# A change to a kernel

A Trainium2 kernel in raw Bass. Each change is traced through the code before it is run; then its result is given, and at the end why.

## The inputs

From the reference program:

~~~python
kernel_name = 'mk_early_fusion_d2_tok_img256_r4_790c99'
~~~

The reference program's inputs, by name, type and shape:

~~~text
x: float32 [64, 64, 64, 4]
txt: float32 [64, 32, 64]
L0_tok_W: float32 [128, 4]
L0_tok_b: float32 [128]
L0_attn_Win: float32 [64, 64]
L0_attn_bin_: float32 [64]
L0_attn_Wout: float32 [64, 64]
L0_attn_bout: float32 [64]
L0_attn_A: float32 [4, 64, 64]
L0_attn_Bm: float32 [4, 64, 64]
L0_attn_Cm: float32 [4, 64, 64]
L0_attn_Dm: float32 [4, 64, 64]
L0_ffn_gate_w: float32 [64, 16]
L0_ffn_gate_b: float32 [16]
L0_ffn_w1: float32 [16, 64, 128]
L0_ffn_b1: float32 [16, 128]
L0_ffn_w2: float32 [16, 128, 64]
L0_ffn_b2: float32 [16, 64]
L0_ffn_gamma: float32 [64]
L0_ffn_beta: float32 [64]
L1_attn_Wq: float32 [64, 512]
L1_attn_bq: float32 [512]
L1_attn_Wk: float32 [64, 512]
L1_attn_bk: float32 [512]
L1_attn_Wv: float32 [64, 512]
L1_attn_bv: float32 [512]
L1_attn_Wu: float32 [512, 64]
L1_attn_bu: float32 [64]
L1_ffn_U_i: float32 [64, 64]
L1_ffn_V_i: float32 [64, 64]
L1_ffn_b_i: float32 [64]
L1_ffn_U_f: float32 [64, 64]
L1_ffn_V_f: float32 [64, 64]
L1_ffn_b_f: float32 [64]
L1_ffn_U_c: float32 [64, 64]
L1_ffn_V_c: float32 [64, 64]
L1_ffn_b_c: float32 [64]
L1_ffn_U_o: float32 [64, 64]
L1_ffn_V_o: float32 [64, 64]
L1_ffn_b_o: float32 [64]
~~~

## The kernel

This version passes the check below. Parts that the changes do not touch are left out, as marked.

~~~python
from contextlib import ExitStack
import concourse.bass as bass
from concourse import mybir
F32 = mybir.dt.float32
F32R = mybir.dt.float32r
BF16 = mybir.dt.bfloat16
ALU = mybir.AluOpType
ACT = mybir.ActivationFunctionType
AX_X = mybir.AxisListType.X
def early_fusion(nc, x, txt, tok_W, tok_b, Win, bin_, Wout, bout, A, Bm, Cm, Dm,
                 gate_w, gate_b, w1, b1, w2, b2, gamma, beta,
                 Wq, bq, Wk, bk, Wv, bv, Wu, bu,
                 U_i, V_i, b_i, U_c, V_c, b_c, U_o, V_o, b_o, out):
    NB, TX, D, NF = x.shape
    TT = txt.shape[1]
    T = TX + TT
    NM = T // 2
    NK = NM // 2
    TOK = T * NB
    L = A.shape[0]
    HD = tok_W.shape[0]
    E, _, F = w1.shape
    NH = Wq.shape[1] // D
    NP = NH // 2
# ... lines 25 to 27 left out
    NC = NM // CH
    KC = 4
    NJ = NK // KC
    QM = 4
    NQ = NM // QM
    GB = 4
# ... lines 34 to 36 left out
    with ExitStack() as ctx:
        def sb(name, shape, dt=F32):
            return ctx.enter_context(nc.sbuf_tensor(name, shape, dt))
# ... lines 40 to 42 left out
        X = sb("X", [128, NM, D])
        UT = sb("UT", [128, NK, 2, D])
        UF = sb("UF", [128, NK, 128])
        Y1 = sb("Y1", [128, NM * D])
        Y2 = sb("Y2", [128, NM * D])
        XC = sb("XC", [128, NM * D])
        BIG = sb("BIG", [128, 32 * D * NF])
        XS = sb("XS", [128, TOK], F32R)
        ident = sb("ident", [128, 128])
        identb = sb("identb", [128, 128], BF16)
# ... lines 53 to 67 left out
        WQKh = sb("WQKh", [128, 2, NH * D], F32R)
        WQKl = sb("WQKl", [128, 2, NH * D], F32R)
        WB = sb("WB", [128, L, WBW + 1])
        scr = sb("scr", [128, 1])
# ... lines 72 to 81 stand in the diff
        w2s = sb("w2s", [F, E, D])
# ... lines 83 to 89 stand in the diff
        XSg = sb("XSg", [128, 2, GB, T], F32R)
        mask = sb("mask", [T, NP, T], BF16)
        valid = sb("valid", [T, 1])
        Wvs = sb("Wvs", [D, NH * D])
# ... lines 94 to 99 left out
        am = sb("am", [T, 4, 4, NH])
# ... lines 101 to 104 left out
        sems = {}
        def S(name):
            if name not in sems:
# ... lines 108 to 116 stand in the diff
        Rb = Y2[:, 0:2048].rearrange("p (a c) -> p a c", a=4)
        Hb = XC[:, 0:2048].rearrange("p (a c) -> p a c", a=4)
        XF = BIG[0:D + 1, 0:TOK]
        CW = 1024
        Xcen, Xsqr, Xnrm = [t[:, 0:512].rearrange("p (m d) -> p m d", d=D) for t in (XC, Y2, Y1)]
        AO = BIG[:, 0:TOK]
        QK = [t.rearrange("p (a c) -> p a c", a=2 * NP) for t in (UT[:, :, :, :].rearrange("p k h d -> p (k h d)"),
                                                                  UF[:, :, :].rearrange("p k c -> p (k c)"))]
        Pb = Y1[0:T, 0:4 * NH * T].rearrange("p (n a h j) -> p n a h j", n=4, a=2, h=NP)
        XT = XC[0:T, NP * GB * T:NP * GB * T + 2 * GB * D].rearrange("p (n b d) -> p n b d", n=2, b=GB)
        PT = Y2[0:T, 0:2 * NH * T].rearrange("p (n a c) -> p n a c", n=2, a=2)
# ... lines 128 to 137 left out
        Ynrm = Y1[:, 1024:1536].rearrange("p (m d) -> p m d", d=D)
# ... lines 139 to 187 left out
        def ln_pool(pool, p, dst, order=range(NC)):
            for i, c in enumerate(order):
# ... lines 190 to 194 left out
                pool.tensor_tensor(dst(c), XC[:, c * 512:c * 512 + 512].rearrange("p (a d) -> p a d", d=D),
                                   st[:, 3, sc].unsqueeze(2).to_broadcast([128, CH, D]), ALU.mult).then_inc(S("ln_o"), 1)
# ... lines 197 to 200 left out
        def ln_part(r):
            return slice(r * CH, (r + 1) * CH)
# ... lines 203 to 208 left out
        def bank4(b):
            return PS[:, b, :].rearrange("p (k c) -> p k c", k=KC)
        def grant(eng, name, n):
            for _ in range(n):
# ... lines 213 to 218 stand in the diff
                if c >= 2:
                    pe.wait_ge(S("xs_l"), 2 * (c - 1))
                for k in range(4):
                    last = pe.transpose(PS[:, 4 + c % 2, k * 128:k * 128 + 128],
                                        X[:, c * CH + 2 * k:c * CH + 2 * k + 2, :].rearrange("p m d -> p (m d)"), ident[:, :])
                last.then_inc(S("xs_tp"), 1)
                if c:
                    after(c - 1)
            after(NC - 1)
        def xs_act(act, after):
# ... lines 229 to 247 stand in the diff
        def att_loop(eng, step):
            for k in range(8):
                step(0, k, first=True)
            with eng.Fori(1, NB // 8 - 1) as i:
                for k in range(8):
                    step(i, k)
            for k in range(8):
                step(NB // 8 - 1, k, last=True)
            for k in range(DRAIN):
                step(NB // 8, k, drain=True)
        block = ctx.enter_context(nc.Block())
        @block.sync
        def _(sp):
            sp.dma_start(wtok[:, 0:NF], tok_W).then_inc(S("ld_tok"), 16)
            sp.dma_start(wtok[:, NF:NF + 1], tok_b.rearrange("(p a) -> p a", a=1)).then_inc(S("ld_tok"), 16)
            xv = x.rearrange("b (m s) i f -> s b m (i f)", s=2)
            for c in XFOLD:
                for s in range(2):
                    sp.dma_start(Xr[64 * s:64 * s + 64, c * CH:(c + 1) * CH, :],
                                 xv[s, :, c * CH:(c + 1) * CH, :]).then_inc(S("ld_x%d" % c), 16)
            tv = txt.rearrange("b (m s) d -> s b m d", s=2)
            for s in range(2):
                sp.dma_start(H[64 * s:64 * s + 64, TX // 2:NM, :], tv[s]).then_inc(S("ld_txt"), 16)
            sp.wait_ge(S("bds0"), 1)
            for s in range(2):
                r = slice(64 * s, 64 * s + 64)
                sp.dma_start(bds[r, 0, r], Win).then_inc(S("ld_bd"), 16)
                sp.dma_start(bds[r, 1:L + 1, r], Dm.rearrange("l o i -> o l i")).then_inc(S("ld_bd"), 16)
                sp.dma_start(bds[r, L + 1, r], Wout).then_inc(S("ld_bd"), 16)
# ... lines 277 to 283 stand in the diff
                sp.dma_start(WQs[64 * s:64 * s + 64, 1, :], Wk).then_inc(S("ld_w1"), 16)
            sp.dma_start(b1s[:, :], b1).then_inc(S("ld_moe"), 16)
            sp.dma_start(w2s[:, :, :], w2.rearrange("e f h -> f e h")).then_inc(S("ld_moe"), 16)
            for g in range(3):
                sp.dma_start(b2f[E * g:E * g + E, 0, :], b2).then_inc(S("ld_moe"), 16)
            for k in range(2):
                sp.dma_start(bqk[:, k, :], (bq, bk)[k].rearrange("(c p) -> p c", p=128), allow_slow_non_contiguous=True).then_inc(S("ld_at"), 16)
            sp.dma_start(bvs[:, :], bv.rearrange("(c p) -> p c", p=128), allow_slow_non_contiguous=True).then_inc(S("ld_at"), 16)
            sp.dma_start(bus[0:D, 0:1], bu.rearrange("(p a) -> p a", a=1)).then_inc(S("ld_at"), 16)
            sp.dma_start(Wvs[:, :], Wv).then_inc(S("ld_at"), 16)
            sp.dma_start(Wus[:, :, :], Wu.rearrange("(c p) o -> p c o", p=128)).then_inc(S("ld_at"), 16)
            for dst, lo, hi in ((UIO, (U_i, b_i), (U_o, b_o)), (UG, (U_c, b_c), None), (VIO, (V_i, None), (V_o, None)),
                                (VG, (V_c, None), None)):
                for h, (w, b) in enumerate((lo, hi) if hi else (lo,)):
                    sp.dma_start(dst[0:D, 64 * h:64 * h + 64], w).then_inc(S("ld_ls"), 16)
                    if b is not None:
                        sp.dma_start(dst[D:D + 1, 64 * h:64 * h + 64], b.rearrange("(a n) -> a n", a=1)).then_inc(S("ld_ls"), 16)
            for t, v, n in ((gbr, gate_b, E), (gam, gamma, D), (bet, beta, D)):
                sp.dma_start(t[:, :], v.rearrange("(a n) -> a n", a=1).to_broadcast([128, n])).then_inc(S("ld_moe"), 16)
            ov = out.rearrange("b (m s) d -> s b m d", s=2)
            with sp.Fori(0, T // 4) as i:
                sp.wait_ge(S("l_out"), 2 * i + 2)
                for h in range(2):
                    sp.dma_start(ov[h, :, bass.ds(2 * i, 2), :], X[64 * h:64 * h + 64, bass.ds(2 * i, 2), :]).then_inc(S("st"), 16)
            sp.wait_ge(S("st"), 16 * 2 * (T // 4))
        @block.gpsimd
        def _(pool):
            done = {}
            def seq(ins, name):
                done[name] = done.get(name, 0) + 1
                ins.then_inc(S(name), 1)
                pool.wait_ge(S(name), done[name])
            seq(pool.memset(bds[:, :, :], 0.0), "bds0")
            seq(pool.memset(ident[:, :], 0.0), "id0")
            seq(pool.affine_select(out=ident[:, :], in_=ident[:, :], compare_op=ALU.not_equal, fill=1.0,
                               base=0, pattern=[[-1, 128]], channel_multiplier=1), "ident")
            seq(pool.memset(o128[:, :], 1.0 / HD), "cst")
            seq(pool.memset(cD[:, :], 1.0 / D), "cst")
            seq(pool.memset(mhalf[:, :], -0.5), "cst")
            seq(pool.memset(WB[:, :, :], 0.0), "cst")
            seq(pool.memset(lnab[:, :, 0], 1.0 / D), "cst")
            seq(pool.memset(lnab[:, :, 1], EPS), "cst")
            seq(pool.memset(lnab[:, L - 1, 0:1], (1.0 + EPS) / D), "cst")
            seq(pool.memset(lnab[:, L - 1, 1:2], EPS * EPS), "cst")
# ... lines 328 to 335 stand in the diff
                               pattern=[[0, NP], [-1, T]], channel_multiplier=1), "mask")
            seq(pool.affine_select(out=valid[:, :], in_=valid[:, :], compare_op=ALU.is_gt, fill=0.0, base=0,
                               pattern=[[0, 1]], channel_multiplier=1), "mask")
# ... lines 339 to 348 stand in the diff
                seq(pool.tensor_scalar(t, t, f, None, ALU.mult), "wsc")
            pool.wait_ge(S("ld_moe"), 16 * 8)
            seq(pool.memset(b2p[:, :, D:2 * D], 0.0), "b2z")
            for i in range(3):
                seq(pool.tensor_copy(b2p[:, i, 0:D], b2f[:, i % 2, :]), "b2c")
                if i < 2:
                    seq(pool.tensor_tensor(b2f[:, (i + 1) % 2, :], b2f[:, i % 2, :], b2p[:, i, 0:D], ALU.subtract), "b2c")
            pool.wait_ge(S("ln_c"), NC)
            pool.wait_ge(S("ld_bd"), 16 * 8)
            pool.tensor_tensor(H[:, :, :], H[:, :, :], boutr[:, :].unsqueeze(1).to_broadcast([128, NM, D]), ALU.add).then_inc(S("hb"), 1)
            with pool.Fori(0, L) as l:
# ... lines 360 to 363 left out
            pool.tensor_tensor(H[:, :, :], H[:, :, :], bet[:, :].unsqueeze(1).to_broadcast([128, NM, D]), ALU.add).then_inc(S("hb"), 1)
# ... lines 365 to 367 left out
            with pool.Fori(0, NC - 1) as j:
                for r, dst in ((0, Ygam), (1, Ynrm)):
                    power(j, r)
                    pool.wait_ge(S("ln_r"), ln_no(j, r))
                    pool.tensor_tensor(dst, Ycen[:, r, :, :], st[:, 3, ln_part(r)].unsqueeze(2).to_broadcast([128, CH, D]),
                                       ALU.mult).then_inc(S("ln_o"), 1)
                    if r == 0:
                        pool.wait_ge(S("ln_o"), ln_no(j, r))
                        pool.tensor_tensor(dst, dst, gam[:, :].unsqueeze(1).to_broadcast([128, CH, D]), ALU.mult).then_inc(S("f_g"), 1)
# ... lines 377 to 379 left out
            def step(i, k, first=False, last=False, drain=False):
# ... lines 381 to 404 left out
        def _(act):
# ... lines 406 to 415 left out
            for i, c in enumerate(XFOLD):
                act.wait_ge(S("ld_x%d" % c), 32)
                act.activation(H[:, c * CH:(c + 1) * CH, :].rearrange("p m d -> p (m d)"), xcol(c, 0), ACT.Identity,
                               bias=wm[:, NF:NF + 1], scale=wm[:, 0:1]).then_inc(S("tok0"), 1)
# ... lines 420 to 427 left out
            with act.Fori(0, L) as l:
                act.activation(scr[:, :], mhalf[:, 0:1], ACT.Gelu)
                for w in range(NJ + 3):
                    if w < NJ:
# ... lines 432 to 435 left out
                        for a in range(2 * KC):
                            last = act.activation(Y2[:, sl][:, a * D:(a + 1) * D], PS[:, w % 3, a * D:(a + 1) * D], ACT.Gelu,
                                                bias=Cc[:, w * KC + a // 2, a % 2:a % 2 + 1])
# ... lines 439 to 444 left out
                    if 0 <= w - 3 < NJ:
                        j = w - 3
                        act.wait_ge(S("s_tp"), l * NJ + NJ + j + 1)
                        act.activation(UF[:, j * KC:(j + 1) * KC, :], bank4(4 + j % 2), ACT.Copy).then_inc(S("s_uf"), 1)
            ln_act(act, 1)
            def gates_exp(p):
                m = slice(*GPART[p])
                act.wait_ge(S("gchain"), gates_done(p, GEXP))
                act.activation(gs[:, 4, m], gs[:, 3, m], ACT.Exp).then_inc(S("g_exp"), 1)
            xs_act(act, lambda c: gates_exp(0) if c == 4 else None)
            act.wait_ge(S("p_wvt"), 1)
# ... lines 456 to 462 stand in the diff
                act.wait_ge(S("ln_c"), ln_no(j, r))
                act.activation(Ysqr[:, r, :, :], Ycen[:, r, :, :], ACT.Square).then_inc(S("ln_q"), 1)
# ... lines 465 to 496 stand in the diff
                hi_part(NC - 1, a)
            def q_evac(g, par, tile, bank):
                sc, bi = (D ** -0.5, bqk[:, 0, tile:tile + 1]) if tile < NP else (1.0, bqk[:, 1, tile - NP:tile - NP + 1])
                act.wait_ge(S("a_q"), 2 * NP * g + tile + 1)
                act.activation(QK[par][:, tile, :], PS[:, bank, 0:GB * T], ACT.Identity, bias=bi, scale=sc).then_inc(S("q_ev"), 1)
            def step(i, k, first=False, last=False, drain=False):
                B, g, bb = 8 * i + k, 2 * i + k // 4, k % 4
                nextq = not drain and not (last and k >= 4)
                if (bb == 0 and not first) or (drain and k == 3):
# ... lines 506 to 508 left out
                    ps = PS[:, 1, 0:GB * T].rearrange("p (b t) -> p b t", b=GB)
                    act.activation(o[:, :, 1:T], ps[:, :, 1:T], ACT.Identity, bias=bus[:, 1:2]).then_inc(S("o_ev"), 1)
                    act.activation(o[:, :, 0:1], ps[:, :, 0:1], ACT.Identity, bias=bus[:, 0:1]).then_inc(S("o_ev"), 1)
                if bb == 1 and not drain:
# ... lines 513 to 515 left out
                    act.activation(XT[:, (k // 4) % 2, :, :], PS[0:T, 1, 0:GB * D].rearrange("p (b d) -> p b d", d=D), ACT.Copy).then_inc(S("xt_ev"), 1)
# ... lines 517 to 575 left out
        def _(dve):
# ... lines 577 to 591 left out
            for i, c in enumerate(XFOLD):
                dve.wait_ge(S("tok0"), i + 1)
                hc = H[:, c * CH:(c + 1) * CH, :].rearrange("p m d -> p (m d)")
                for f in range(1, NF):
                    if f > 1:
                        dve.wait_ge(S("tokf"), (NF - 1) * i + f - 1)
                    dve.scalar_tensor_tensor(hc, xcol(c, f), wm[:, f:f + 1], hc, ALU.mult, ALU.add).then_inc(S("tokf"), 1)
                krylov(i)
            def ready(c):
                if c in XFOLD:
                    dve.wait_ge(S("tokf"), (NF - 1) * (XFOLD.index(c) + 1))
# ... lines 603 to 614 left out
            for j in range(NJ):
                dve.wait_ge(S("w_mm"), j + 1)
                dve.tensor_tensor(ssm_cols(UT, j).rearrange("p (a d) -> p a d", d=D),
                                  PS[:, j % 3, :].rearrange("p (a d) -> p a d", d=D),
# ... lines 619 to 630 stand in the diff
                for s in range(2):
                    dve.tensor_copy(Cc[64 * s:64 * s + 64, :, :], cps[:, :, :, s]).then_inc(S("s_cc"), 1)
                dve.wait_ge(S("s_cc"), 2 * l + 2)
                def back(j):
                    n = l * NJ + j + 1
                    sj = slice(j * KC * 2, (j + 1) * KC * 2)
                    dve.wait_ge(S("s_q"), n)
                    dve.tensor_reduce(st[:, 2, sj], Y2[:, j * 512:j * 512 + 512].rearrange("p (a d) -> p a d", d=D),
                                      AX_X, ALU.add).then_inc(S("s_v0"), 1)
                    dve.wait_ge(S("s_v0"), n)
                    dve.tensor_scalar(st[:, 2, sj], st[:, 2, sj], lnab[:, bass.ds(l, 1), 0], lnab[:, bass.ds(l, 1), 1],
                                      ALU.mult, ALU.add).then_inc(S("s_v"), 1)
                for j in range(NJ):
# ... lines 644 to 648 left out
                    dve.tensor_tensor(y, Y2[:, j * 512:j * 512 + 512], ssm_cols(UT, j), ALU.add).then_inc(S("s_y"), 1)
# ... lines 650 to 652 left out
                    dve.tensor_reduce(st[:, 0, sj], y3, AX_X, ALU.add).then_inc(S("s_s"), 1)
                    dve.wait_ge(S("s_s"), n)
                    dve.scalar_tensor_tensor(XC[:, j * 512:j * 512 + 512].rearrange("p (a d) -> p a d", d=D),
                                             st[:, 0, sj].unsqueeze(2).to_broadcast([128, KC * 2, D]), -1.0 / D, y3,
                                             ALU.mult, ALU.add).then_inc(S("s_c"), 1)
                back(NJ - 1)
            dve.wait_ge(S("hb"), 1)
            for j in range(NJ):
                dve.wait_ge(S("o_mm"), j + 1)
                hv = view_km(H)[:, j * KC:(j + 1) * KC, :, :]
                dve.tensor_tensor(hv, PS[:, j % 3, :].rearrange("p (k h d) -> p k h d", h=2, d=D), hv, ALU.add).then_inc(S("o_h"), 1)
            ln_dve(dve, 1, H, lambda c: dve.wait_ge(S("o_h"), 2 * (c % (NC // 2)) + 2))
            def gate(p, k):
                a, b = GPART[p]
                n = b - a
                def tile(i):
                    return Y1[:, NM * E * i:NM * E * (i + 1)].rearrange("p (m e) -> p m e", e=E)[:, a:b, :]
                def stat(i):
                    return gs[:, i, a:b]
                def spread(i):
# ... lines 673 to 679 stand in the diff
                elif k == GEXP:
                    dve.wait_ge(S("g_exp"), p + 1)
# ... lines 682 to 718 stand in the diff
                op.then_inc(S("gchain"), 1)
            def first_gates(c):
# ... lines 721 to 732 stand in the diff
            dve.tensor_tensor(bus[0:D, 1:2], PS[0:D, 6, NP * D:NP * D + 1], bus[0:D, 0:1], ALU.add).then_inc(S("NPt"), 1)
            def settle(j, k):
                def step(*ks):
# ... lines 736 to 742 stand in the diff
                        dve.tensor_tensor(y, ps, y, ALU.add).then_inc(S("mo_y"), 1)
                    else:
                        dve.wait_ge(S("mo_tp"), 2 * j + q + 1)
                        dve.tensor_tensor(y, ps, X[:, bass.ds(j * CH + q * QM, QM), :], ALU.add).then_inc(S("mo_y"), 1)
                if step(8):
                    dve.wait_ge(S("f_g"), j + 1)
                    h = H[:, bass.ds(j * CH, CH), :]
                    dve.tensor_tensor(h, h, Ygam, ALU.add).then_inc(S("f_h"), 1)
                    dve.wait_ge(S("f_h"), j + 1)
                r = 0 if k < 8 else 1
                src = H[:, bass.ds(j * CH, CH), :] if r else Ysum
                if step(4, 9):
                    if not r:
                        dve.wait_ge(S("mo_y"), 4 * j + 4)
                    dve.tensor_reduce(st[:, 0, ln_part(r)], src, AX_X, ALU.add).then_inc(S("ln_s"), 1)
                if step(5, 10):
                    dve.wait_ge(S("ln_s"), ln_no(j, r))
                    dve.scalar_tensor_tensor(Ycen[:, r, :, :], st[:, 0, ln_part(r)].unsqueeze(2).to_broadcast([128, CH, D]), -1.0 / D,
                                             src, ALU.mult, ALU.add).then_inc(S("ln_c"), 1)
                if step(6, 11):
                    dve.wait_ge(S("ln_q"), ln_no(j, r))
                    dve.tensor_reduce(st[:, 2, ln_part(r)], Ysqr[:, r, :, :], AX_X, ALU.add).then_inc(S("ln_v0"), 1)
                if step(7, 12):
                    dve.wait_ge(S("ln_v0"), ln_no(j, r))
                    dve.tensor_scalar(st[:, 2, ln_part(r)], st[:, 2, ln_part(r)], 1.0 / D, EPS, ALU.mult, ALU.add).then_inc(S("ln_v"), 1)
# ... lines 768 to 776 stand in the diff
                        n = i * 2 * E + qq * E + e
                        dve.wait_ge(S("m_r"), n + 5)
                        dve.wait_ge(S("m_g"), n + 1)
                        dve.wait_ge(S("m_d"), n + 1)
# ... lines 781 to 796 stand in the diff
                    dst = (Ygam, Ynrm)[r]
                    dve.wait_ge(S("ln_r"), ln_no(NC - 1, r))
                    dve.tensor_tensor(dst, Ycen[:, r, :, :], st[:, 3, ln_part(r)].unsqueeze(2).to_broadcast([128, CH, D]),
                                      ALU.mult).then_inc(S("ln_o"), 1)
                    if r == 0:
                        dve.wait_ge(S("ln_o"), ln_no(NC - 1, r))
                        dve.tensor_tensor(dst, dst, gam[:, :].unsqueeze(1).to_broadcast([128, CH, D]), ALU.mult).then_inc(S("f_g"), 1)
            xsb = XS[:, :].rearrange("p (t b) -> p b t", b=NB)
            def step(i, k, first=False, last=False, drain=False):
                B, g, bb = 8 * i + k, 2 * i + k // 4, k % 4
                gp = (k // 4) % 2
                if bb == 2 and not drain and not last:
                    dve.wait_ge(S("a_q"), 2 * NP * g + 2 * NP)
                    dve.wait_ge(S("a_xt"), g + 1)
                    dve.tensor_copy(XSg[:, gp, :, :], xsb[:, bass.ds(GB * g + 2 * GB, GB), :]).then_inc(S("a_st"), 1)
                if has(1, k, first, drain):
                    s1 = am[:, (k - 1) % 4, :, :]
                    dve.wait_ge(S("a_e"), B)
                    dve.tensor_reduce(s1[:, 1, :], Pb[:, (k - 1) % 4, :, :, :].rearrange("p a h j -> p (a h) j"),
                                      AX_X, ALU.add).then_inc(S("a_sm"), 1)
                    dve.wait_ge(S("a_sm"), B)
                    dve.reciprocal(s1[:, 2, :], s1[:, 1, :]).then_inc(S("a_rc"), 1)
                    dve.wait_ge(S("a_rc"), B)
                    dve.tensor_scalar(s1[:, 3, :], s1[:, 2, :], valid[:, 0:1], None, ALU.mult).then_inc(S("a_rv"), 1)
                if drain:
                    return
                ps = PS[0:T, 2 + 2 * (k % 2):4 + 2 * (k % 2), 0:NP * T].rearrange("p a (h j) -> p a h j", h=NP)
# ... lines 824 to 837 left out
            def att_residual(c):
                for a in range(2):
                    for q in (2 * c, 2 * c + 1):
                        ps = PS[:, 4 + q % 4, :].rearrange("p (m a d) -> p m a d", a=2, d=D)
# ... lines 842 to 905 left out
        def _(pe):
# ... lines 907 to 1023 left out
            for j in range(NJ):
# ... lines 1025 to 1028 left out
                    pe.wait_ge(S("o_h"), j - 2)
                for k in range(KC):
                    last = pe.matmul(PS[:, j % 3, k * 128:k * 128 + 128], UF[:, j * KC + k, :], bdt[:, L + 1, :], start=True, stop=True)
# ... lines 1032 to 1043 stand in the diff
            for c in range(NP):
                last = pe.transpose(PS[:, 7, c * D:(c + 1) * D], Wvs[:, c * 128:(c + 1) * 128], ident[0:D, 0:D])
            last.then_inc(S("p_wvt"), 1)
            pe.wait_ge(S("WvT"), 1)
            for c in range(NP):
                for a in range(2):
                    r = slice(64 * a, 64 * a + 64)
                    pe.matmul(PS[r, 6, c * D:(c + 1) * D], WvT[r, c, :], Wus[r, c, :], start=True, stop=True)
            for c in range(NP):
                last = pe.matmul(PS[0:D, 6, NP * D:NP * D + 1], Wus[:, c, :], bvs[:, c:c + 1], start=(c == 0), stop=(c == NP - 1))
# ... lines 1054 to 1128 stand in the diff
                for a in range(2):
                    last = pe.matmul(PS[:, bank, 0:GB * T], W[a][:, tile // NP, (tile % NP) * 128:(tile % NP + 1) * 128],
                                     XSg[:, par, :, :].rearrange("p b t -> p (b t)"), start=(a == 0), stop=(a == 1))
                last.then_inc(S("a_q"), 1)
            def step(i, k, first=False, last=False, drain=False):
                B, g, bb = 8 * i + k, 2 * i + k // 4, k % 4
                gp = (k // 4) % 2
# ... lines 1136 to 1301 left out
~~~

## The check

Each version is built for the chip and then run in the instruction-level simulator with its race detector on. The run must end, and the outputs must be finite and agree with the reference within bounds. A version can fail by a data race, a semaphore race, a deadlock, NaN or inf, wrong values, a read of memory that it has not written, or a refusal by the build. The simulator fills memory that was never written with NaN and refuses most reads of bytes that still belong to an earlier tile.

## Change 1, to the kernel above

~~~diff
--- before.py
+++ after.py
@@ -72,10 +72,8 @@
         lnab = sb("lnab", [128, L, 2])
         Cc = sb("Cc", [128, NK, 2])
         st = sb("st", [128, 4, NM])
-        W1h = sb("W1h", [128, E, F], F32R)
-        W1l = sb("W1l", [128, E, F], F32R)
+        W1f = sb("W1f", [128, E, F])
         GWs = sb("GWs", [128, E])
-        GWhl = sb("GWhl", [128, 2, E], F32R)
         gbr = sb("gbr", [128, E])
         b1s = sb("b1s", [E, F])
         b1T = sb("b1T", [F, E])
@@ -83,7 +81,7 @@
         b2f = sb("b2f", [3 * E, 2, D])
         b2p = sb("b2p", [3 * E, 3, 2 * D], BF16)
         gs = sb("gs", [128, 8, NM])
-        sel = sb("sel", [3 * E, E, F], BF16)
+        sel = sb("sel", [64 + 3 * E, E, F], BF16)
         rev = sb("rev", [128, E])
         gam = sb("gam", [128, D])
         bet = sb("bet", [128, D])
@@ -108,9 +106,10 @@
                 sems[name] = sem(name)
             return sems[name]
         PS = ctx.enter_context(nc.psum_tensor("PS", [128, 8, 512], F32))
-        W1s = Y1[:, 0:E * F].rearrange("p (e f) -> p e f", e=E)
-        WQs = Y1[:, E * F:E * F + 2 * NH * D].rearrange("p (a c) -> p a c", a=2)
-        GPT = UT[:, :, :, :].rearrange("p k h d -> p (k h d)").bitcast(BF16)[:, 0:NM * 3 * E]
+        WQs = Y1[:, 0:2 * NH * D].rearrange("p (a c) -> p a c", a=2)
+        GPX = UT[:, :, :, :].rearrange("p k h d -> p (k h d)").bitcast(BF16)
+        GPT = GPX[:, 0:NM * 3 * E]
+        XD = XS[:, :].bitcast(F32)
         GP = UF[:, :, :].rearrange("p k c -> p (k c)").bitcast(BF16)
         PSb = PS[:, :, :].bitcast(BF16)
         MO = BIG[:, 0:2 * 512]
@@ -213,6 +212,8 @@
                 eng.nop().then_inc(S(name), 1)
         def XSp():
             return XS[:, :].rearrange("p (m a c) -> p m a c", a=2, c=128)
+        def XDp():
+            return XD.rearrange("p (m a c) -> p m a c", a=2, c=128)
         def xs_pe(pe, lnp, after):
             for c in range(NC):
                 pe.wait_ge(S("ln_o"), lnp * NC + c + 1)
@@ -229,19 +230,20 @@
             for c in range(NC):
                 act.wait_ge(S("xs_tp"), c + 1)
                 for a in range(2):
-                    act.activation(XSp()[0:64, 4 * c:4 * c + 4, a, :], bank4(4 + c % 2)[64 * a:64 * a + 64], ACT.Copy).then_inc(S("xs_h"), 1)
+                    act.activation(XDp()[0:64, 4 * c:4 * c + 4, a, :], bank4(4 + c % 2)[64 * a:64 * a + 64], ACT.Copy).then_inc(S("xs_h"), 1)
                 after(c)
         def xs_dve(dve, after):
             for c in range(NC):
                 for a in range(2):
                     dve.wait_ge(S("xs_h"), 2 * c + a + 1)
-                    dve.tensor_tensor(XSp()[64:128, 4 * c:4 * c + 4, a, :], bank4(4 + c % 2)[64 * a:64 * a + 64],
-                                      XSp()[0:64, 4 * c:4 * c + 4, a, :].bitcast(F32), ALU.subtract).then_inc(S("xs_l"), 1)
+                    dve.tensor_copy(XDp()[64:128, 4 * c:4 * c + 4, a, :], bank4(4 + c % 2)[64 * a:64 * a + 64]).then_inc(S("xs_l"), 1)
                 after(c)
         GPART = ((0, 2 * CH), (2 * CH, NM))
-        GOPS, GEXP = 25, 14
+        GOPS, GEXP = 24, 13
         def gates_done(p, k):
             return GOPS * p + k
+        def gate_bank(c):
+            return 2 + c if c < 2 else 7
         def has(d, k, first, drain):
             return not (first and k < d) and not (drain and k >= d)
         DRAIN = 4
@@ -277,7 +279,7 @@
             sp.dma_start(binr[:, :], bin_.rearrange("(a n) -> a n", a=1).to_broadcast([128, D])).then_inc(S("ld_bd"), 16)
             sp.dma_start(boutr[:, :], bout.rearrange("(a n) -> a n", a=1).to_broadcast([128, D])).then_inc(S("ld_bd"), 16)
             for s in range(2):
-                sp.dma_start(W1s[64 * s:64 * s + 64, :, :],
+                sp.dma_start(W1f[64 * s:64 * s + 64, :, :],
                              w1.rearrange("e h f -> h e f")).then_inc(S("ld_w1"), 16)
                 sp.dma_start(GWs[64 * s:64 * s + 64, :], gate_w).then_inc(S("ld_w1"), 16)
                 sp.dma_start(WQs[64 * s:64 * s + 64, 0, :], Wq).then_inc(S("ld_w1"), 16)
@@ -328,8 +330,9 @@
             seq(pool.tensor_copy(identb[:, :], ident[:, :]), "identb")
             seq(pool.memset(sel[:, :, :], 0.0), "sel")
             for g in range(3):
-                seq(pool.affine_select(out=sel[:, :, :], in_=sel[:, :, :], compare_op=ALU.not_equal, fill=1.0,
-                                   base=-E * g, pattern=[[-1, E], [0, F]], channel_multiplier=1), "sel")
+                for r in range(2):
+                    seq(pool.affine_select(out=sel[:, :, :], in_=sel[:, :, :], compare_op=ALU.not_equal, fill=1.0,
+                                       base=-E * g - 64 * r, pattern=[[-1, E], [0, F]], channel_multiplier=1), "sel")
             seq(pool.memset(mask[:, :, :], 0.0), "mask")
             seq(pool.memset(valid[:, :], 1.0), "mask")
             seq(pool.affine_select(out=mask[:, :, :], in_=mask[:, :, :], compare_op=ALU.is_gt, fill=NEG, base=0,
@@ -339,10 +342,8 @@
             for e in range(E):
                 seq(pool.memset(rev[:, e:e + 1], float(E - e)), "rev")
             ln_pool(pool, 0, lambda c: halves(X)[:, c % (NC // 2) * CH:(c % (NC // 2) + 1) * CH, c // (NC // 2), :], order=FOLD)
-            for i, (w, h, lo) in enumerate(((W1s, W1h, W1l), (WQs, WQKh, WQKl), (GWs, GWhl[:, 0, :], GWhl[:, 1, :]))):
-                pool.wait_ge(S("whi"), i + 1)
-                seq(pool.tensor_tensor(lo[:, :, :] if i < 2 else lo, w[:, :, :] if i < 2 else w[:, :],
-                                   (h[:, :, :] if i < 2 else h).bitcast(F32), ALU.subtract), "wlo")
+            pool.wait_ge(S("whi"), 1)
+            seq(pool.tensor_tensor(WQKl[:, :, :], WQs[:, :, :], WQKh[:, :, :].bitcast(F32), ALU.subtract), "wlo")
             pool.wait_ge(S("ld_at"), 16 * 6)
             pool.wait_ge(S("ld_ls"), 16 * 9)
             for t, f in ((bqk[:, 0, :], D ** -0.5), (UIO[:, :], 0.5), (VIO[:, :], 0.25), (VG[:, :], 0.5)):
@@ -456,7 +457,7 @@
             act.activation(WvT[:, :, :], PS[:, 7, 0:NP * D].rearrange("p (c d) -> p c d", d=D), ACT.Copy).then_inc(S("WvT"), 1)
             def gates_out(c):
                 act.wait_ge(S("gp_tp"), c + 1)
-                act.activation(GP[0:3 * E, c * CW:(c + 1) * CW], PSb[0:3 * E, 2 + c % 2, :], ACT.Copy).then_inc(S("gp"), 1)
+                act.activation(GP[0:64 + 3 * E, c * CW:(c + 1) * CW], PSb[0:64 + 3 * E, gate_bank(c), :], ACT.Copy).then_inc(S("gp"), 1)
             for c in range(2):
                 gates_out(c)
             def square(j, r):
@@ -465,32 +466,33 @@
             def hi_part(j, a):
                 if a == 0:
                     act.wait_ge(S("xs_tp"), NC + j + 1)
-                act.activation(XSp()[0:64, bass.ds(4 * j, 4), a, :], bank4(2)[64 * a:64 * a + 64], ACT.Copy).then_inc(S("xs_h"), 1)
+                act.activation(XSp()[0:64, bass.ds(4 * j, 4), a, :], bank4(7)[64 * a:64 * a + 64], ACT.Copy).then_inc(S("xs_h"), 1)
             def experts(i, first=False):
                 for qq in range(2):
                     for e in range(E):
                         n = i * 2 * E + qq * E + e
+                        P = qq * (E // 2) + e // 2
                         act.wait_ge(S("m_z"), n + 1)
                         act.wait_ge(S("m_h"), n + 1)
-                        act.activation(Rb[:, e % 4, :], PS[:, e % 2, :], ACT.Relu, bias=b1T[:, e:e + 1]).then_inc(S("m_r"), 1)
-                        if e == 2 and not (first and qq == 0):
+                        act.activation(Rb[:, e % 4, :], PS[:, e % 4, :], ACT.Relu, bias=b1T[:, e:e + 1]).then_inc(S("m_r"), 1)
+                        if e == 1 and not (first and qq == 0):
                             act.wait_ge(S("m_d"), i * 2 * E + qq * E + 4)
-                            act.activation(MO[:, (1 - qq) * 512:(2 - qq) * 512], PS[:, 7 - qq, :], ACT.Copy).then_inc(S("m_mo"), 1)
+                            act.activation(MO[:, (1 - qq) * 512:(2 - qq) * 512], PS[:, 6, :], ACT.Copy).then_inc(S("m_mo"), 1)
                         if first and (qq, e) == (0, 12):
                             gates_exp(1)
-                        if first and (qq, e) in ((1, 13), (1, 14)):
-                            for c in range(NC - 4 + 2 * (e - 13), NC - 2 + 2 * (e - 13)):
-                                gates_out(c)
-                        if not first:
-                            if (qq, e) in ((0, 11), (1, 4)):
-                                square(i - 1, qq)
-                            if (qq, e) in ((1, 11), (1, 12)):
-                                hi_part(i - 1, e - 11)
+                        if first and P >= 12 and e % 2:
+                            gates_out(P - 10)
+                        if not first and e % 2:
+                            if P in (7, 12):
+                                square(i - 1, (P - 7) // 5)
+                            if P == 14:
+                                hi_part(i - 1, 0)
+                                hi_part(i - 1, 1)
             experts(0, first=True)
             with act.Fori(1, NC) as i:
                 experts(i)
             act.wait_ge(S("m_d"), NQ * E + 4)
-            act.activation(MO[:, 512:1024], PS[:, 7, :], ACT.Copy).then_inc(S("m_mo"), 1)
+            act.activation(MO[:, 512:1024], PS[:, 6, :], ACT.Copy).then_inc(S("m_mo"), 1)
             for r in range(2):
                 square(NC - 1, r)
             for a in range(2):
@@ -619,12 +621,10 @@
                                   binr[:, :].unsqueeze(1).to_broadcast([128, KC * 2, D]), ALU.add).then_inc(S("w_u"), 1)
                 if j == 1:
                     dve.wait_ge(S("ld_w1"), 16 * 8)
-                    dve.tensor_copy(W1h[:, :, :], W1s[:, :, :]).then_inc(S("whi"), 1)
                     dve.tensor_copy(WQKh[:, :, :], WQs[:, :, :]).then_inc(S("whi"), 1)
-                    dve.tensor_copy(GWhl[:, 0, :], GWs[:, :]).then_inc(S("whi"), 1)
             dve.wait_ge(S("p_b1"), 1)
             dve.tensor_copy(b1T[:, :], PS[:, 7, 0:E]).then_inc(S("b1T"), 1)
-            dve.wait_ge(S("wlo"), 3)
+            dve.wait_ge(S("wlo"), 1)
             with dve.Fori(0, L) as l:
                 dve.wait_ge(S("s_cps"), l + 1)
                 cps = PS[0:64, 6, 0:T].rearrange("p (h k s) -> p k h s", h=2, s=2)
@@ -673,7 +673,7 @@
                     return stat(i).unsqueeze(2).to_broadcast([128, n, E])
                 LG, SC, K1, K2 = tile(0), tile(1), tile(2), tile(3)
                 revb = rev[:, :].unsqueeze(1).to_broadcast([128, n, E])
-                lps = PS[:, 0:NM // 16, :].rearrange("p b (m a e) -> p (b m) a e", a=2, e=E)[:, a:b, :, :]
+                lps = PS[:, 2 * p:2 * p + 2, 0:n // 2 * E].rearrange("p r (q e) -> p q r e", e=E)
                 gp = GPT.rearrange("p (m g e) -> p m g e", g=3, e=E)[:, a:b, :, :]
                 if k == 0:
                     dve.wait_ge(S("gt_mm"), b // CH)
@@ -682,37 +682,36 @@
                 if p or k:
                     dve.wait_ge(S("gchain"), gates_done(p, k))
                 if k == 0:
-                    op = dve.tensor_tensor(LG, lps[:, :, 1, :], gbr[:, :].unsqueeze(1).to_broadcast([128, n, E]), ALU.add)
-                elif k == 1:
-                    op = dve.tensor_tensor(LG, lps[:, :, 0, :], LG, ALU.add)
+                    op = dve.tensor_tensor(LG.rearrange("p (q r) e -> p q r e", r=2), lps,
+                                           gbr[:, :].unsqueeze(1).unsqueeze(1).to_broadcast([128, n // 2, 2, E]), ALU.add)
+                elif k in (1, 7):
+                    op = dve.tensor_reduce(stat(k // 7), LG, AX_X, ALU.max)
                 elif k in (2, 8):
-                    op = dve.tensor_reduce(stat(k // 8), LG, AX_X, ALU.max)
+                    op = dve.tensor_tensor(SC, LG, spread(k // 8), ALU.is_equal)
                 elif k in (3, 9):
-                    op = dve.tensor_tensor(SC, LG, spread(k // 8), ALU.is_equal)
+                    op = dve.tensor_tensor(SC, SC, revb, ALU.mult)
                 elif k in (4, 10):
-                    op = dve.tensor_tensor(SC, SC, revb, ALU.mult)
+                    op = dve.tensor_reduce(stat(2), SC, AX_X, ALU.max)
                 elif k in (5, 11):
-                    op = dve.tensor_reduce(stat(2), SC, AX_X, ALU.max)
-                elif k in (6, 12):
-                    op = dve.tensor_tensor(K1 if k == 6 else K2, revb, spread(2), ALU.is_equal)
-                elif k == 7:
+                    op = dve.tensor_tensor(K1 if k == 5 else K2, revb, spread(2), ALU.is_equal)
+                elif k == 6:
                     op = dve.scalar_tensor_tensor(LG, K1, -3e38, LG, ALU.mult, ALU.add)
+                elif k == 12:
+                    op = dve.tensor_tensor(stat(3), stat(1), stat(0), ALU.subtract)
                 elif k == 13:
-                    op = dve.tensor_tensor(stat(3), stat(1), stat(0), ALU.subtract)
+                    op = dve.tensor_scalar(stat(5), stat(4), 1.0, None, ALU.add)
                 elif k == 14:
-                    op = dve.tensor_scalar(stat(5), stat(4), 1.0, None, ALU.add)
+                    op = dve.reciprocal(stat(6), stat(5))
                 elif k == 15:
-                    op = dve.reciprocal(stat(6), stat(5))
-                elif k == 16:
                     op = dve.tensor_tensor(stat(7), stat(4), stat(6), ALU.mult)
-                elif k in (17, 18):
-                    K = K1 if k == 17 else K2
-                    op = dve.tensor_tensor(K, K, spread(k - 11), ALU.mult)
-                elif k == 19:
+                elif k in (16, 17):
+                    K = K1 if k == 16 else K2
+                    op = dve.tensor_tensor(K, K, spread(k - 10), ALU.mult)
+                elif k == 18:
                     op = dve.tensor_tensor(LG, K1, K2, ALU.add)
-                elif k in (20, 22, 24):
-                    op = dve.tensor_copy(gp[:, :, (k - 20) // 2, :], (LG, SC, K1)[(k - 20) // 2])
-                elif k == 21:
+                elif k in (19, 21, 23):
+                    op = dve.tensor_copy(gp[:, :, (k - 19) // 2, :], (LG, SC, K1)[(k - 19) // 2])
+                elif k == 20:
                     op = dve.tensor_tensor(SC, LG, gp[:, :, 0, :], ALU.subtract)
                 else:
                     op = dve.tensor_tensor(K1, SC, gp[:, :, 1, :], ALU.subtract)
@@ -721,12 +720,13 @@
                 if c == 1:
                     dve.wait_ge(S("ld_moe"), 16 * 8)
                     dve.wait_ge(S("rev"), E)
+                    for m in (GPART[1][0], NM):
+                        dve.memset(GPX[:, m * 3 * E:(m + 1) * 3 * E], 0.0).then_inc(S("gpz"), 1)
                 if c >= 2:
-                    for k in range((0, 7, 14, 20)[c - 2], (7, 14, 20, GOPS)[c - 2]):
+                    for k in range((0, 6, 13, 19)[c - 2], (6, 13, 19, GOPS)[c - 2]):
                         gate(0, k)
             xs_dve(dve, first_gates)
-            for k in range(2):
-                gate(1, k)
+            gate(1, 0)
             dve.wait_ge(S("p_np"), 1)
             dve.memset(bus[D:128, :], 0.0).then_inc(S("bus0"), 1)
             dve.tensor_copy(NPt[:, :, :], PS[:, 6, 0:NP * D].rearrange("p (c d) -> p c d", d=D)).then_inc(S("NPt"), 1)
@@ -736,7 +736,7 @@
                     return k in ks
                 if step(0, 1, 2, 3):
                     q, odd = k // 2, k % 2
-                    ps = PS[:, 2 + q, :].rearrange("p (m a d) -> p m a d", a=2, d=D)[:, :, odd, :]
+                    ps = PS[:, 7, :].rearrange("p (m a d) -> p m a d", a=2, d=D)[:, :, odd, :]
                     y = Ysum[:, q * QM:(q + 1) * QM, :]
                     if odd:
                         dve.wait_ge(S("mo_y"), 4 * j + k)
@@ -768,9 +768,9 @@
                 if step(13, 14):
                     a = k - 13
                     dve.wait_ge(S("xs_h"), 2 * (NC + j) + a + 1)
-                    dve.tensor_tensor(XSp()[64:128, bass.ds(4 * j, 4), a, :], bank4(2)[64 * a:64 * a + 64],
+                    dve.tensor_tensor(XSp()[64:128, bass.ds(4 * j, 4), a, :], bank4(7)[64 * a:64 * a + 64],
                                       XSp()[0:64, bass.ds(4 * j, 4), a, :].bitcast(F32), ALU.subtract).then_inc(S("xs_l"), 1)
-            SETTLE = [(0, e) for e in (5, 6, 7, 8, 9, 10, 12, 13)] + [(1, e) for e in (1, 2, 3, 5, 6, 12, 13)]
+            SETTLE = {2: (0, 1), 4: (2, 3), 5: (4,), 6: (5,), 7: (6, 7), 9: (8,), 10: (9,), 11: (10,), 12: (11, 12), 15: (13, 14)}
             def experts(i, first=False):
                 for qq in range(2):
                     for e in range(E):
@@ -781,16 +781,17 @@
                         dve.tensor_tensor(Hb[:, e % 4, :], PS[:, 4 + e % 2, :], Rb[:, e % 4, :], ALU.mult).then_inc(S("m_h"), 1)
                         step = qq * E + e
                         if first and step < 12:
-                            gate(1, step + 2)
-                        if first and GEXP <= step < GOPS:
-                            gate(1, step)
-                        if not first and (qq, e) in SETTLE:
-                            settle(i - 1, SETTLE.index((qq, e)))
+                            gate(1, step + 1)
+                        if first and 14 <= step <= GOPS:
+                            gate(1, step - 1)
+                        if not first and e % 2:
+                            for k in SETTLE.get(step // 2, ()):
+                                settle(i - 1, k)
             experts(0, first=True)
             dve.wait_ge(S("hb"), 2)
             with dve.Fori(1, NC) as i:
                 experts(i)
-            for k in range(len(SETTLE)):
+            for k in range(15):
                 settle(NC - 1, k)
                 if k in (7, 12):
                     r = 0 if k == 7 else 1
@@ -1032,12 +1033,15 @@
                 last.then_inc(S("o_mm"), 1)
             def logits(c):
                 if c == 0:
-                    pe.wait_ge(S("wlo"), 3)
+                    pe.wait_ge(S("ld_w1"), 16 * 8)
                     pe.wait_ge(S("o_h"), NJ)
                 pe.wait_ge(S("xs_l"), 2 * c + 2)
                 for m in range(c * CH, (c + 1) * CH):
-                    last = pe.matmul(PS[:, m // 16, (m % 16) * 2 * E:(m % 16 + 1) * 2 * E], XS[:, m * 128:(m + 1) * 128],
-                                     GWhl[:, :, :].rearrange("p a e -> p (a e)"), start=True, stop=True)
+                    r = slice(64 * (m % 2), 64 * (m % 2) + 64)
+                    p = int(m >= GPART[1][0])
+                    o = (m - GPART[p][0]) // 2 * E
+                    last = pe.matmul(PS[:, 2 * p + m % 2, o:o + E], XD[r, m * 128:(m + 1) * 128],
+                                     GWs[r, :], start=True, stop=True)
                 last.then_inc(S("gt_mm"), 1)
             xs_pe(pe, 1, logits)
             pe.wait_ge(S("ld_at"), 16 * 6)
@@ -1054,75 +1058,84 @@
             last.then_inc(S("p_np"), 1)
             def gates_turn(c):
                 if c >= 2:
-                    pe.wait_ge(S("gp"), c - 1)
+                    pe.wait_ge(S("gp"), c)
                 for k in range(8):
-                    last = pe.transpose(PSb[0:3 * E, 2 + c % 2, k * 128:(k + 1) * 128],
-                                        GPT[:, (c * 8 + k) * 3 * E:(c * 8 + k + 1) * 3 * E], identb[:, :])
+                    o = (c * 8 + k) * 3 * E
+                    for r in range(2):
+                        last = pe.transpose(PSb[64 * r:64 * r + 64, gate_bank(c), k * 128:(k + 1) * 128], GPX[:, o:o + 64], identb[:, :])
                 last.then_inc(S("gp_tp"), 1)
-            pe.wait_ge(S("gchain"), gates_done(1, 2))
+            pe.wait_ge(S("gchain"), gates_done(1, 1))
+            pe.wait_ge(S("gpz"), 2)
             pe.wait_ge(S("identb"), 1)
             for c in range(2):
                 gates_turn(c)
             pe.wait_ge(S("NPt"), 2)
             pe.wait_ge(S("b2c"), 5)
             pe.wait_ge(S("b2z"), 1)
-            pe.wait_ge(S("sel"), 4)
+            pe.wait_ge(S("sel"), 7)
             pe.wait_ge(S("ld_moe"), 16 * 8)
             grant(pe, "m_r", 4)
             grant(pe, "m_h", 4)
             grant(pe, "m_d", 4)
             grant(pe, "m_mo", 2)
-            def sums_out(j):
-                pe.wait_ge(S("m_mo"), 2 * j + 4)
-                pe.wait_ge(S("xs_l"), 2 * (NC + j))
-                for q in range(2):
-                    for k in range(QM):
-                        last = pe.transpose(PS[:, 2 + q, k * 128:(k + 1) * 128], MO[:, q * 512 + k * 128:q * 512 + (k + 1) * 128], ident[:, :])
-                    last.then_inc(S("mo_tp"), 1)
+            def sums_out(j, q):
+                pe.wait_ge(S("m_mo"), 2 * j + q + 3)
+                if q:
+                    pe.wait_ge(S("mo_y"), 4 * j + 2)
+                else:
+                    pe.wait_ge(S("xs_l"), 2 * (NC + j))
+                for k in range(QM):
+                    last = pe.transpose(PS[:, 7, k * 128:(k + 1) * 128], MO[:, q * 512 + k * 128:q * 512 + (k + 1) * 128], ident[:, :])
+                last.then_inc(S("mo_tp"), 1)
             def norm_out(j):
                 pe.wait_ge(S("ln_o"), ln_no(j, 1))
+                pe.wait_ge(S("mo_y"), 4 * j + 4)
                 for k in range(4):
-                    last = pe.transpose(PS[:, 2, k * 128:k * 128 + 128], Ynrm[:, 2 * k:2 * k + 2, :].rearrange("p m d -> p (m d)"), ident[:, :])
+                    last = pe.transpose(PS[:, 7, k * 128:k * 128 + 128], Ynrm[:, 2 * k:2 * k + 2, :].rearrange("p m d -> p (m d)"), ident[:, :])
                 last.then_inc(S("xs_tp"), 1)
-            def experts(i, first=False):
-                for qq in range(2):
-                    col = i * 1024 + qq * 512
-                    def down(q, e):
-                        pe.wait_ge(S("m_h"), i * 2 * E + q * E + e + 5)
-                        pe.matmul(PS[64 * (e % 2):64 * (e % 2) + 64, 6 + q % 2, :], w2s[:, e, :], Hb[:, e % 4, :],
-                                  start=False, stop=(e >= E - 2)).then_inc(S("m_d"), 1)
-                    for e in range(E):
-                        n = i * 2 * E + qq * E + e
-                        if e == 0:
-                            pe.wait_ge(S("gp"), i + 1)
-                            pe.wait_ge(S("m_mo"), i * 2 + qq + 1)
-                        pe.wait_ge(S("m_h"), n + 3)
-                        pe.wait_ge(S("m_r"), n + 1)
-                        pe.matmul(PS[:, e % 2, :], W1h[:, e, :], XS[:, bass.ds(col, 512)], start=True, stop=False)
-                        pe.matmul(PS[:, e % 2, :], W1l[:, e, :], XS[:, bass.ds(col, 512)], start=False, stop=True).then_inc(S("m_z"), 1)
-                        if e == 0:
-                            for g in range(3):
-                                pe.matmul(PS[:, 6 + qq, :], b2p[:, g, :], GP[0:3 * E, bass.ds(col, 512)], start=(g == 0), stop=False)
-                        pe.matmul(PS[:, 4 + e % 2, :], sel[:, e, :], GP[0:3 * E, bass.ds(col, 512)], start=True, stop=True).then_inc(S("m_g"), 1)
-                        if e % 2 and not (first and qq == 0 and e == 1):
-                            down(qq if e > 1 else qq - 1, (e - 3) % E)
-                            down(qq if e > 1 else qq - 1, (e - 2) % E)
-                        if first and (qq, e) in ((1, 12), (1, 14)):
-                            pe.wait_ge(S("gchain"), gates_done(1, GOPS))
-                            for c in range(NC - 4 + (e - 12), NC - 2 + (e - 12)):
-                                gates_turn(c)
-                        if not first and (qq, e) == (0, 4):
-                            sums_out(i - 1)
-                        if not first and (qq, e) == (1, 10):
-                            norm_out(i - 1)
-            experts(0, first=True)
-            with pe.Fori(1, NC) as i:
-                experts(i)
-            for e in (E - 2, E - 1):
-                pe.wait_ge(S("m_h"), NQ * E - E + e + 5)
-                pe.matmul(PS[64 * (e % 2):64 * (e % 2) + 64, 6 + (NQ - 1) % 2, :], w2s[:, e, :], Hb[:, e % 4, :],
-                          start=False, stop=True).then_inc(S("m_d"), 1)
-            sums_out(NC - 1)
+            def down(n):
+                q, p = n // E, n % E
+                if p == 0:
+                    pe.wait_ge(S("m_mo"), q + 2)
+                    for g in range(3):
+                        pe.matmul(PS[:, 6, :], b2p[:, g, :], GP[0:3 * E, q * 512:(q + 1) * 512], start=(g == 0), stop=False)
+                for e in (p, p + 1):
+                    pe.matmul(PS[64 * (e % 2):64 * (e % 2) + 64, 6, :], w2s[:, e, :], Hb[:, e % 4, :],
+                              start=False, stop=(p == E - 2)).then_inc(S("m_d"), 1)
+            def up(n):
+                q, p = n // E, n % E
+                pe.wait_ge(S("m_r"), n + 2)
+                for e in (p, p + 1):
+                    r = slice(64 * (e % 2), 64 * (e % 2) + 64)
+                    pe.matmul(PS[:, e % 4, :], W1f[r, e, :], XD[r, q * 512:(q + 1) * 512], start=True, stop=True).then_inc(S("m_z"), 1)
+            def weigh(n):
+                q, p = n // E, n % E
+                pe.wait_ge(S("m_h"), n + 4)
+                for e in (p, p + 1):
+                    r = slice(64 * (e % 2), 64 * (e % 2) + 3 * E)
+                    pe.matmul(PS[:, 4 + e % 2, :], sel[r, e, :], GP[r, q * 512:(q + 1) * 512], start=True, stop=True).then_inc(S("m_g"), 1)
+            for n in range(0, NQ * E, 2):
+                i, P = n // (2 * E), n // 2 % E
+                if n == 0:
+                    pe.wait_ge(S("gp"), 2)
+                if P == 0 and i:
+                    pe.wait_ge(S("gp"), i + 1)
+                up(n)
+                weigh(n)
+                if n:
+                    down(n - 2)
+                if i == 0 and P >= 12:
+                    if P == 12:
+                        pe.wait_ge(S("gchain"), gates_done(1, GOPS))
+                    gates_turn(P - 10)
+                if i and P in (2, 4):
+                    sums_out(i - 1, P // 4)
+                if i and P == 14:
+                    norm_out(i - 1)
+            pe.wait_ge(S("m_h"), NQ * E + 4)
+            down(NQ * E - 2)
+            for q in range(2):
+                sums_out(NC - 1, q)
             norm_out(NC - 1)
             def q_tile(par, tile, bank):
                 W = (WQKh, WQKl)
~~~

### Trace

1. Hunks in order.
- Buffers: W1h, W1l and GWhl go, W1f (F32) comes, and sel grows to 64+3E partitions.
- Aliases: WQs moves to Y1[:, 0:2·NH·D]; GPX, GPT and XD (F32 view of XS) are defined.
- xs_act/xs_dve: both halves of XS now hold full x. GOPS/GEXP become 24/13; gate_bank gives 2, 3, 7.
- sync: w1 goes to W1f. pool: sel gets six selects; one wlo remains.
- ACT: gates_out covers 112 partitions, z uses banks e%4, MO comes from bank 6, hi_part reads bank 7, slots move.
- DVE: one whi, wlo 1, new lps view, gate renumbering, gpz memsets, SETTLE dict on odd experts, settle on bank 7.
- PE: logits by row half, gates_turn twice per block, unrolled expert loop by pairs.

2. Constants. Old code turned gates c=0,1 and then NC-4..NC-1, so NC=6. With CH=8, NM=48, T=96, NQ=12. E=16, F=128, D=64. GPART is (0,16),(16,48). Gate chunks at P=12..15 give gates_out(P-10)=2..5, complete.

3. Loads. ld_w1 has 2·4 DMAs, so 128; PE waits `16 * 8` in logits(0), covering GWs and W1f. WQs takes columns 0:1024 of Y1, which W1s occupied over the same window. DVE copies WQKh (whi 1), pool subtracts (wlo 1), and DVE waits wlo 1 before the layer loop. Does PE lose its order to WQKl, since wait wlo 3 went? DVE's wait precedes the o_h increments that PE awaits (`S("o_h"), NJ`), so the order survives.

4. xs phase. ACT writes XD[0:64], then DVE, after xs_h, copies to XD[64:128]. While DVE reads half a=0 ACT may read a=1: partitions 0-63 against 64-127, different quadrants. logits waits xs_l 2c+2, covering both halves by transitivity.

5. logits. m=0 uses rows 0-63, bank 0; m=1 rows 64-127, bank 1; m=16 bank 2, o=0; m=47 bank 3, o=15·16=240. The Trainium skill's PSUM page forbids different row tiles in one bank at once; parity of row half equals parity of bank, so none meet. The DVE view "p r (q e) -> p q r e" gives token 2q+r, matching LG. Three free dims fit the three-3-D-pattern layout. gate(0,0) reads banks 0,1 after gt_mm 2, while later logits write 2,3.

6. Gate renumbering. k=1/7 max to stat 0/1, 2/8 equal, 3/9 times rev, 4/10 max, 5/11 K1/K2, 6 masks, 12 subtracts, exp after 13 ops, 13..15 form stats 5..7, 16/17 use spread 6/7, 18 adds, 19..23 split. p=0 ranges cover 0..23. p=1: gate(1,0), steps 0..11 give 1..12, steps 14..24 give 13..23. gates_exp(1) at e=12 waits 37=24+13, reached at DVE step 11; DVE waits g_exp 2 at step 14. It closes.

7. gates_turn reads GPX columns m·48..m·48+64. Does m=15 read unwritten bytes, and m=47 run past? DVE memsets blocks 16 and 48 and PE waits gpz 2. The later gate(1,19) write over block 16 is at step 20, after m_g 21, which follows those transposes in PE order. Rows 48-63 of GP receive finite leftovers, but weigh reads only 0:48 and 64:112. sel bases -16g-64r place ones at 64r+16g+e; count 1+6=7 matches the wait.

8. gates_turn(0) overwrites bank 2 after gchain 25, so gate(1,0) has read banks 2,3. up(2) writes banks 2,3 after gp 2. For c≥2 in bank 7 the wait gp≥c means chunk c-1 was evacuated; for c=2, WvT was awaited earlier. At P=12 PE waits gchain 48: DVE step 24 needs z and g of n=24, issued by up(24) and weigh(24) just above, and m_d real 21, given by down(20). No cycle.

9. Expert semaphores, grants of 4. up(n) waits m_r n+2, real n-2: experts n-4 and n-3, owners of the same banks, are read. weigh(n) waits m_h n+4, real n: banks 4,5 free. down(n-2) has no m_h wait of its own; weigh(n) before it already required experts n-2 and n-1. First trip: n=0, both waits meet the grants. Middle: n=36 needs real m_r 34, m_h 36. Last: `S("m_h"), NQ * E + 4` then down(190). Rb is guarded by m_h n+1, Hb by m_d n+1.

10. Bank 6, now single. down(qE) waits m_mo q+2, i.e. all earlier quarters copied. ACT copies at e=1 after m_d real qE, which down(qE-2) supplies at PE iteration qE, before down(qE) stalls at qE+2. ACT needs only up(qE) to get there, so no deadlock. The g=0 start clears the whole bank before this quarter's downs, which then add. Could the bias (48 rows) collide with the adjacent 128-row down? The PSUM page's measured fault concerns two row tiles of one tiling mode; bias starts at row 0 and down spans all rows, hence they share rows and are not two disjoint tiles. A small doubt stays.

11. Bank 7. sums_out(j,0) waits xs_l 2(NC+j), the prior norm fully read; (j,1) waits mo_y 4j+2; norm_out waits mo_y 4j+4. For j=0 the previous reader is gates_out(5): ACT runs it after relu 31, and up(36) already required relu 33; ACT's queue is strict FIFO. MO half q waits m_mo 2j+q+3; its overwrite by ACT waits m_d of downs later than the transposes, and the TensorE page states MATMULs complete in program order.

12. SETTLE against ACT/PE. k=0,1 at P=2 follow sums_out at P=2; k=2,3 at P=4 likewise. k=5 at P=6 feeds square at P=7, used by k=6 at P=7; k=10 at P=11 feeds square at P=12, used by k=11. norm_out at P=14 needs k=12 plus pool; hi_part at P=14 needs norm_out; k=13,14 at P=15 need hi_part. Every arrow points forward.

13. Tail. m_mo for sums_out(5,1) is 14: 2 grants, 11 loop copies, one final copy after m_d 196. settle(5,k) runs 0..14. hi_part writes chunk i-1 of XS while up reads chunk i. The attention lines after it are left out.

14. Weighing. No fault survives. The riskiest new access is the shared bank 7, closed by `pe.wait_ge(S("mo_y"), 4 * j + 2)` and `2 * (NC + j)`, together with row halves split by bank parity. The forecast is that the version passes, with residual doubt over mixed row extents in bank 6 and the unseen lines.

Verdict before the run: it passes the check (chance of passing: 82 in 100).

### Result

The version passed the check. It also gave the right result on a Trainium2 chip.

## Why change 1 passed

A near version produced NaN or inf:

~~~text
NonfiniteError: PS has 1 nan elements, 0.0008719308035714285%
~~~

From that version to this one:

~~~diff
--- before.py
+++ after.py
@@ -721,5 +721,6 @@
                     dve.wait_ge(S("ld_moe"), 16 * 8)
                     dve.wait_ge(S("rev"), E)
-                    dve.memset(GPX[:, NM * 3 * E:NM * 3 * E + 64 - 3 * E], 0.0).then_inc(S("gpz"), 1)
+                    for m in (GPART[1][0], NM):
+                        dve.memset(GPX[:, m * 3 * E:(m + 1) * 3 * E], 0.0).then_inc(S("gpz"), 1)
                 if c >= 2:
                     for k in range((0, 6, 13, 19)[c - 2], (6, 13, 19, GOPS)[c - 2]):
@@ -1065,5 +1066,5 @@
                 last.then_inc(S("gp_tp"), 1)
             pe.wait_ge(S("gchain"), gates_done(1, 1))
-            pe.wait_ge(S("gpz"), 1)
+            pe.wait_ge(S("gpz"), 2)
             pe.wait_ge(S("identb"), 1)
             for c in range(2):
~~~

The easiest place to break is the widened transpose in `gates_turn`. It reads `GPX[:, o:o + 64]` while a token block holds only 3E = 48 columns, so each read takes 16 columns of the next block.

Chunk 1 ends with block 15, columns 720 to 784, and so reaches into block 16. That block belongs to part 1, and its first group is written only by `gate(1, 19)`, at DVE step 20. PE has waited for no more than `gates_done(1, 1)`. Block 47 likewise reaches into block 48, which no gate writes.

The passing version zeroes both: `for m in (GPART[1][0], NM)`, with `pe.wait_ge(S("gpz"), 2)`. The near version zeroed only the 16 columns after block 47. Its message gives 1 NaN at 0.00087193 %, or 114688 elements. That is 112 × 1024, the shape `gates_out` reads as `PSb[0:64 + 3 * E, gate_bank(c), :]`.

The message does not name the source. The only columns that are read and that the two versions zero differently are in block 16, so the NaN came from there, into one of rows 48 to 63; it is likely a float32 leftover of `UT`, read as bf16. The deciding rule, from the message, is that the checker refuses a NaN in the PSUM operand read. `weigh` and the bias matmuls skip rows 48 to 63, so harm to the near version's result on a chip is not expected; not run.

The trace in hindsight. The forecast was right. Step 7 decided it: it asked whether block 15 reads past its own columns, and closed that with the two memsets and the wait for `gpz` 2; of these the near version lacks the memset of block 16 and the second count. Its order for the later `gate(1,19)` write also holds, since step 20 waits for `m_g` 21.

Step 10 argued the mixed row extents in bank 6 partly by inference; the passing check and the right chip result leave no failure there in those runs. Step 13 left the attention lines, which are not printed, unexamined.

To carry over. When an operand is widened beyond its own block to fill a tile, check who has written the extra columns before the first such read, at the end of each separately written part as well as at the end of the buffer.
